# A change to a kernel

A Trainium2 kernel in raw Bass. Each change is traced through the code before it is run; then its result is given, and at the end why.

## The inputs

From the reference program:

~~~python
kernel_name = 'mk_xattn_seq_d2_seqx_r8_6b010e'
~~~

The reference program's inputs, by name, type and shape:

~~~text
x: float32 [64, 128, 160]
ctx_768: float32 [64, 77, 96]
L0_xattn_n1_g: float32 [160]
L0_xattn_n1_b: float32 [160]
L0_xattn_q1: float32 [160, 160]
L0_xattn_k1: float32 [160, 160]
L0_xattn_v1: float32 [160, 160]
L0_xattn_o1_w: float32 [160, 160]
L0_xattn_o1_b: float32 [160]
L0_xattn_n2_g: float32 [160]
L0_xattn_n2_b: float32 [160]
L0_xattn_q2: float32 [160, 160]
L0_xattn_k2: float32 [96, 160]
L0_xattn_v2: float32 [96, 160]
L0_xattn_o2_w: float32 [160, 160]
L0_xattn_o2_b: float32 [160]
L0_xattn_n3_g: float32 [160]
L0_xattn_n3_b: float32 [160]
L0_xattn_ff_w1: float32 [160, 1280]
L0_xattn_ff_b1: float32 [1280]
L0_xattn_ff_w2: float32 [640, 160]
L0_xattn_ff_b2: float32 [160]
L1_xattn_g1: float32 [160]
L1_xattn_be1: float32 [160]
L1_xattn_wq1: float32 [160, 1280]
L1_xattn_wk1: float32 [160, 1280]
L1_xattn_wv1: float32 [160, 1280]
L1_xattn_wo1: float32 [1280, 160]
L1_xattn_bo1: float32 [160]
L1_xattn_g2: float32 [160]
L1_xattn_be2: float32 [160]
L1_xattn_wq2: float32 [160, 1280]
L1_xattn_wk2: float32 [96, 1280]
L1_xattn_wv2: float32 [96, 1280]
L1_xattn_wo2: float32 [1280, 160]
L1_xattn_bo2: float32 [160]
L1_xattn_g3: float32 [160]
L1_xattn_be3: float32 [160]
L1_xattn_w_ff1: float32 [160, 1280]
L1_xattn_b_ff1: float32 [1280]
L1_xattn_w_ff2: float32 [640, 160]
L1_xattn_b_ff2: float32 [160]
~~~

## The kernel

This version passes the check below. Parts that the changes do not touch are left out, as marked.

~~~python
import numpy as np
import concourse.bass as bass
from concourse import mybir
from contextlib import ExitStack
F32 = mybir.dt.float32
F32R = mybir.dt.float32r
ALU = mybir.AluOpType
ACT = mybir.ActivationFunctionType
AX = mybir.AxisListType
P = 128
SEQS, TOK, D = 64, 128, 160
CTX_TOK, CTX_D = 77, 96
HEADS = 20
FF = 640
MAIN = 128
REM = D - MAIN
STACK = 3 * REM
GROUP = 4
GROUPS = HEADS // GROUP
PAIR = 2
PSTEPS = PAIR * GROUPS
QSTEPS = 2 * PSTEPS
PAIRS = SEQS // PAIR
# ... lines 24 to 29 stand in the diff
    return not isinstance(count, int) or count > 0
def address(engine, value):
    return value if isinstance(value, int) else engine.snap(value)
def clear(nc, semaphores):
    with nc.Block() as block:
        @block.sync
        def _(sp):
            for semaphore in semaphores:
                sp.sem_clear(semaphore)
class Machine:
    def __init__(self, nc):
        self.nc, self.stage_semaphores = nc, []
    def semaphore(self, ctx, name):
        self.stage_semaphores.append(ctx.enter_context(self.nc.semaphore(name)))
# ... lines 44 to 47 left out
class Norm:
    def __init__(self, m, ctx, tag, bank, done_reading):
        nc = m.nc
        sb = lambda name, shape, dt=F32: ctx.enter_context(nc.sbuf_tensor(f"{tag}_{name}", shape, dt))
        sem = lambda name: m.semaphore(ctx, f"{tag}_{name}")
        self.m, self.bank, self.done_reading = m, bank, done_reading
# ... lines 54 to 68 left out
        self.s_biased = sem("x_biased")
# ... lines 70 to 106 left out
    def gpsimd_bias(self, e, n, seq):
        nc, m = self.m.nc, self.m
        if due(n + 1):
            e.wait_ge(self.s_h, n + 1)
        nc.gpsimd.tensor_tensor(m.xpair(seq), m.xpair(seq), m.out_bias[:].unsqueeze(1).broadcast_to([P, PAIR, D]),
                                ALU.add).then_inc(self.s_biased, 1)
    def tensor_transpose(self, e, n):
# ... lines 114 to 121 left out
        for part in range(2):
            for a in range(PAIR):
                last = nc.tensor.transpose(self.bank[:, part * PAIR * P + a * P: part * PAIR * P + (a + 1) * P],
                                           self.h[:, a, part * P:(part + 1) * P], self.m.ident[:])
        last.then_inc(self.s_hT, 1)
    def scalar_affine(self, e, n, par, parts_used):
# ... lines 128 to 132 left out
        for part in range(2):
            nc.scalar.activation(self.y[:, part, :], self.bank[:, part * PAIR * P:(part + 1) * PAIR * P], ACT.Identity,
                                 bias=m.norm_cols[:, 2 * part + 1:2 * part + 2],
                                 scale=m.norm_cols[:, 2 * part:2 * part + 1]).then_inc(self.s_y, 1)
# ... lines 137 to 141 left out
        nc.scalar.copy(self.high[par][:], self.y[:, 0, :]).then_inc(self.s_high, 1)
        nc.scalar.copy(self.yhigh[:], self.y[:, 1, :]).then_inc(self.s_high, 1)
    def vector_split(self, e, n, par):
        nc, m = self.m.nc, self.m
        if due(n * 2 + 2):
            e.wait_ge(self.s_high, n * 2 + 2)
# ... lines 148 to 154 stand in the diff
        sem = lambda name: m.semaphore(ctx, f"{tag}_{name}")
        WIDE = 1280
        plain = [[sb(f"plain{i}{part}", [P, WIDE]) for part in range(2)] for i in range(len(jobs))]
        scaled = [sb(f"scaled{part}", [P, WIDE]) for part in range(2)]
        rem_high = sb("rem_high", [P, WIDE], F32R)
        s_load = [sem(f"load{i}") for i in range(len(jobs))]
        s_extra = sem("extra")
        s_x = sem("x_in")
        s_scaled = sem("scaled")
# ... lines 164 to 170 stand in the diff
        for i, (src, parts, cols, scale, thrice) in enumerate(jobs):
            for part in range(2 if src.shape[0] == D else 1):
                units.append((i, part, STACK if part else min(MAIN, src.shape[0]), thrice or scale != 1.0))
        @block.sync
        def _(sp):
            for i, (src, parts, cols, scale, thrice) in enumerate(jobs):
                rows = min(MAIN, src.shape[0])
                sp.dma_start(plain[i][0][0:rows, 0:cols], src[0:rows, :]).then_inc(s_load[i], 16)
                if src.shape[0] == D:
                    for c in range(3):
                        sp.dma_start(plain[i][1][c * REM:(c + 1) * REM, 0:cols], src[MAIN:D, :]).then_inc(s_load[i], 16)
            for dst, src in x_loads:
# ... lines 183 to 196 stand in the diff
            laid = rems = 0
            for u, (i, part, rows, first) in enumerate(units):
                src, (high, low, stack), cols, scale, thrice = jobs[i]
                wide = GROUPS * P if thrice else cols
                w = (scaled[part] if first else plain[i][part])[0:rows, 0:wide]
                laid += first
                if first:
                    act.wait_ge(s_scaled, laid)
                else:
                    act.wait_ge(s_load[i], 16 * (4 if src.shape[0] == D else 1))
                if part and rems:
                    act.wait_ge(s_rest, u - 1)
                rems += part
                nc.scalar.copy((rem_high if part else high)[0:rows, 0:wide], w).then_inc(s_high, 1)
            act.wait_ge(s_extra, 16 * len(extra_loads))
        @block.vector
        def _(dve):
            zeros = 0
            for u, (i, part, rows, first) in enumerate(units):
                src, (high, low, stack), cols, scale, thrice = jobs[i]
                wide = GROUPS * P if thrice else cols
                w = plain[i][part][0:rows, 0:cols]
                dve.wait_ge(s_load[i], 16 * (4 if src.shape[0] == D else 1))
                if first and u >= 2:
                    dve.wait_ge(s_rest, u - 1)
                if thrice:
                    t, dh = scaled[part][0:rows, 0:wide], cols // HEADS
                    nc.vector.memset(t, 0.0).then_inc(s_zero, 1)
                    zeros += 1
                    dve.wait_ge(s_zero, zeros)
                    nc.vector.tensor_scalar(
                        t.rearrange("p (h c) -> p h c", h=HEADS)[:, :, 0:3 * dh].rearrange("p h (c d) -> p h c d", c=3),
                        w.rearrange("p (h d) -> p h d", h=HEADS).unsqueeze(2).broadcast_to([rows, HEADS, 3, dh]),
                        scale, None, ALU.mult).then_inc(s_scaled, 1)
                    w = t
                elif first:
                    nc.vector.tensor_scalar(scaled[part][0:rows, 0:wide], w, scale, None, ALU.mult).then_inc(s_scaled, 1)
                    w = scaled[part][0:rows, 0:wide]
                dve.wait_ge(s_high, u + 1)
                if part:
                    nc.vector.scalar_tensor_tensor(
                        out=stack[0:rows, 0:wide], in0=rem_high[0:rows, 0:wide].bitcast(F32),
                        scalar=m.minus_last_row[0:rows, 0:1], in1=w, op0=ALU.mult, op1=ALU.add).then_inc(s_rest, 1)
                else:
                    nc.vector.tensor_tensor(low[0:rows, 0:wide], w, high[0:rows, 0:wide].bitcast(F32),
                                            ALU.subtract).then_inc(s_rest, 1)
def products(nc, out, pairs):
    for i, (stationary, moving) in enumerate(pairs):
        last = nc.tensor.matmul(out, stationary, moving, start=(i == 0), stop=(i == len(pairs) - 1))
    return last
def norm_loads(m, g, b, out_bias):
    loads = []
    for c, v in ((0, g), (1, b)):
        col = v.rearrange("(n a) -> n a", a=1)
# ... lines 251 to 254 left out
def attention(m, tag, dh, cross, g, b, wq, wk, wv, wo, bo, context, x_loads=()):
    nc = m.nc
    small = dh < 32
    NK = CTX_TOK if cross else TOK
    TILES = GROUPS if small else HEADS * dh // P
# ... lines 260 to 277 stand in the diff
        bank = lambda name: ctx.enter_context(nc.psum_tensor(f"{tag}_{name}_bank", [P, 512], F32))
        packed = small or cross
        scores_banks = ctx.enter_context(nc.psum_tensor(f"{tag}_scores_banks", [P, 2, 512], F32))
        SCORES_LAG = 1 if packed else 0
        def head_scores(k, j):
            bank, col = (k % 2, j * NK) if packed else (j % 2, (j // 2) * NK)
            return scores_banks[:, bank, col:col + NK]
        pt_bank, out_bank, qk_bank, v_bank, y_bank, h_bank = (bank(x) for x in ("pt", "out", "qk", "v", "y", "h"))
        s_ctx_high = sem("ctx_high")
        s_ctx_split = sem("ctx_split")
        norm = Norm(m, ctx, tag, h_bank, (lambda n: (s_ctx_split, n)) if cross else (lambda n: (s_ctx_split, 0)))
        if small:
            qstack = [sb(f"qstack{i}", [P, TILES, PAIR * P], F32R) for i in range(2)]
            kstack = sb("kstack", [P, TILES, PAIR * NK], F32R)
            kblocks = [sb(f"kblocks{i}", [P, TILES, PAIR, GROUP * NK], F32R) for i in range(2)]
# ... lines 293 to 307 stand in the diff
            ctx_low = [sb(f"ctx_low{i}", [P, PAIR * NK], F32R) for i in range(2)]
        s_ctx = [sem(f"ctx_in{i}") for i in range(2)]
        s_ctxT = sem("ctxT")
        s_scores = sem("scores")
        s_negmax = sem("negmax_ready")
        s_exp = sem("exp")
        s_rsums = sem("rsums_ready")
        s_probs = sem("probs_ready")
# ... lines 316 to 321 stand in the diff
        s_qkproj = sem("qkproj")
        s_qkhigh = sem("qkhigh")
        s_qk = sem("qk_ready")
        s_kblocks = [sem(f"kblocks{i}_ready") for i in range(2)]
# ... lines 326 to 332 stand in the diff
        number = lambda q, k: q * QSTEPS + k
        pair_of = lambda q, k: q * 2 + k // PSTEPS
        seq_of = lambda q, k: q * 4 + k // GROUPS
        def tile_at(q, k):
            s = k % PSTEPS
            if not live(pair_of(q, k) + 1, PAIRS):
                return None
            return s, (k // PSTEPS + 1) % 2, (pair_of(q, k) + 1) * PSTEPS + s
        def chunk_at(q, k):
            s = k % PSTEPS
            if not live(pair_of(q, k) + 1, PAIRS):
                return None
            if small:
                if s not in (GROUPS, GROUPS + 1):
                    return None
                a, c = s - GROUPS, 0
# ... lines 349 to 361 stand in the diff
            def step(q, k):
                n, ahead = number(q, k), pair_of(q, k) + 2
                if cross and k % PSTEPS == 0 and live(ahead, PAIRS):
                    par = (k // PSTEPS) % 2
                    source = context(address(sp, q * 4 + 2 * (k // PSTEPS) + 4))
                    if due(ahead - 1):
                        sp.wait_ge(s_ctxT, ahead - 1)
                    sp.dma_start(ctx_in[par][0:NK, :, :], source).then_inc(s_ctx[par], 16)
                if small and k % PSTEPS == GROUPS and live(ahead - 1, PAIRS):
                    par = (k // PSTEPS + 1) % 2
                    if isinstance(n, int) and n < 0:
                        sp.wait_ge(s_zero, len(zeroed))
                    if due((ahead - 1) * PSTEPS + GROUPS):
                        sp.wait_ge(s_qk, (ahead - 1) * PSTEPS + GROUPS)
                    for j in range(GROUP):
                        rows = slice(32 * j, 32 * j + 32)
                        sp.dma_start(kblocks[par][rows, :, :, j * NK:(j + 1) * NK].bitcast(F32),
                                     kstack[rows, :, :].bitcast(F32).rearrange("p t (a k) -> p t a k", a=PAIR)).then_inc(s_kblocks[par], 16)
            run(sp, step)
        @block.gpsimd
# ... lines 382 to 394 stand in the diff
                    nc.gpsimd.tensor_tensor(probs[i][:], probs[i][:], rsums[i][:].unsqueeze(2).broadcast_to([P, GROUP, NK]),
                                            ALU.mult).then_inc(s_probs, 1)
            run(pool, step)
        @block.scalar
        def _(act):
            def step(q, k):
                n, s, ahead = number(q, k), k % PSTEPS, pair_of(q, k) + 2
                tile = tile_at(q, k)
                if tile and small:
# ... lines 404 to 409 left out
                    nc.scalar.copy(qk_high[t % 2][:, 0:width], qk_bank[:, 0:width]).then_inc(s_qkhigh, 1)
                if live(n, STEPS):
                    i = k % 4
                    if due(n + 1):
                        act.wait_ge(s_negmax, n + 1)
# ... lines 415 to 422 stand in the diff
                    if due(r + 1):
                        act.wait_ge(s_qkproj, r + 1)
                    if due(n):
                        act.wait_ge(s_scores, n)
                    if cross:
                        if isinstance(n, int) and n < 0:
                            act.wait_ge(s_zero, len(zeroed))
                        nc.scalar.copy(qk[par][:, t, 0:PAIR * P], qk_bank[:, 0:PAIR * P])
                        for half in range(2):
                            rows = slice(half * dh, (half + 1) * dh)
                            last = nc.scalar.copy(
                                qk[par][rows, t, PAIR * P:].rearrange("p (a b k) -> p a b k", a=PAIR, b=2)[:, :, half, :],
                                qk_bank[rows, PAIR * P:PAIR * P + PAIR * NK].rearrange("p (a k) -> p a k", a=PAIR))
# ... lines 436 to 448 stand in the diff
                    if due(r + 1):
                        act.wait_ge(s_vproj, r + 1)
                    if due((pair_of(q, k) - 1) * PSTEPS + (a + 1) * GROUPS):
# ... lines 452 to 458 stand in the diff
                        nc.scalar.copy(v[slot][0:NK, c * GROUP:(c + 1) * GROUP, :],
                                       v_bank[0:NK, 0:VCH].rearrange("p (h d) -> p h d", h=GROUP)).then_inc(s_v, 1)
                if s == 4 and live(ahead, PAIRS):
                    norm.scalar_affine(act, ahead, (k // PSTEPS) % 2, (s_vproj, (ahead - 1) * VN))
                if cross and s == 6 and live(ahead, PAIRS):
# ... lines 464 to 466 left out
                    if due((ahead - 1) * VN):
                        act.wait_ge(s_vproj, (ahead - 1) * VN)
                    nc.scalar.copy(ctx_high[par][0:CTX_D, :], h_bank[0:CTX_D, 0:PAIR * NK]).then_inc(s_ctx_high, 1)
            run(act, step)
        @block.vector
        def _(dve):
            def step(q, k):
                n, s, ahead = number(q, k), k % PSTEPS, pair_of(q, k) + 2
                seq_ahead = q * 4 + 2 * (k // PSTEPS) + 4
                if s == 1 and live(ahead, PAIRS):
                    norm.wait_stats(dve, ahead)
                if live(n, STEPS):
                    if due(n + 1):
                        dve.wait_ge(s_scores, n + 1)
                    if due(n - 3):
                        dve.wait_ge(s_exp, n - 3)
                    if packed:
                        heads, best = scores_banks[:, k % 2, 0:GROUP * NK].rearrange("p (h k) -> p h k", h=GROUP), negmax[k % 4][:]
                    else:
                        heads = scores_banks[:, :, 0:2 * NK].rearrange("p b (c k) -> p b c k", c=2)
                        best = negmax[k % 4][:].rearrange("p (c b) -> p b c", b=2)
# ... lines 488 to 494 stand in the diff
                    if due(n - 4):
                        dve.wait_ge(s_probs, n - 4)
                    nc.vector.reciprocal(rsums[i][:], sums[i][:]).then_inc(s_rsums, 1)
                tile = tile_at(q, k)
                if tile and small:
# ... lines 500 to 502 left out
                    if s == 0:
                        if due(16 * GROUP * half(q, k)):
                            dve.wait_ge(s_kblocks[(par + 1) % 2], 16 * GROUP * half(q, k))
                    width = PAIR * NK if t < GROUPS else PAIR * P
                    stack, minus = (kstack, m.minus_last8) if t < GROUPS else (qstack[par], m.minus_low8)
# ... lines 508 to 534 stand in the diff
                    norm.vector_stats(dve, ahead, seq_ahead)
                if s == 2 and live(ahead, PAIRS):
                    norm.vector_h(dve, ahead, seq_ahead)
# ... lines 538 to 545 left out
            def half(q, k):
# ... lines 547 to 549 left out
        def _(pe):
            def step(q, k):
# ... lines 552 to 577 left out
                if tile:
# ... lines 579 to 590 left out
                    if not small or t >= GROUPS:
                        last = products(nc, qk_bank[:, 0:PAIR * P],
# ... lines 593 to 597 left out
                    elif cross:
                        ch, cl = ctx_high[tpar][0:CTX_D, :], ctx_low[tpar][0:CTX_D, :]
                        last = products(nc, kout, [(kh[0:CTX_D, cols], ch), (kh[0:CTX_D, cols], cl), (kl[0:CTX_D, cols], ch)])
# ... lines 601 to 613 stand in the diff
                    ca, c, slot, r = chunk
                    tpar = (k // PSTEPS + 1) % 2
                    if due(r):
                        pe.wait_ge(s_v, r)
                    cols = slice(c * VCH, (c + 1) * VCH)
                    vh, vl, vs = m.wparts[2]
                    if cross:
                        tok = slice(ca * NK, (ca + 1) * NK)
                        ch, cl = ctx_high[tpar][0:CTX_D, tok], ctx_low[tpar][0:CTX_D, tok]
                        last = products(nc, v_bank[0:NK, 0:VCH],
                                        [(ch, vh[0:CTX_D, cols]), (ch, vl[0:CTX_D, cols]), (cl, vh[0:CTX_D, cols])])
                    else:
                        tok = slice(ca * P, (ca + 1) * P)
                        hh, hl, hs = norm.high[tpar][:, tok], norm.low[tpar][:, tok], norm.stack[tpar][0:STACK, tok]
# ... lines 628 to 658 stand in the diff
                    norm.tensor_transpose(pe, ahead)
                if cross and s == 6 and live(ahead, PAIRS):
                    cpar = (k // PSTEPS) % 2
                    if due(ahead * 2 + 2):
                        pe.wait_ge(norm.s_y, ahead * 2 + 2)
                    pe.wait_ge(s_ctx[cpar], (q + (k // PSTEPS + 2) // 2 + 1) * 16 if cpar == 0 else (q + (k // PSTEPS + 1) // 2 + 1) * 16)
                    for b2 in range(PAIR):
                        last = nc.tensor.transpose(h_bank[0:CTX_D, b2 * NK:(b2 + 1) * NK], ctx_in[cpar][0:NK, b2, :], m.ident[0:NK, 0:NK])
                    last.then_inc(s_ctxT, 1)
            run(pe, step)
def feed_forward(m, tag, gelu, g, b, w1, b1, w2, b2, out=None):
    nc = m.nc
    TILES = FF // P
    bias1 = m.bias1
    loads = norm_loads(m, g, b, b2)
# ... lines 674 to 676 left out
    with ExitStack() as ctx:
        sb = lambda name, shape, dt=F32: ctx.enter_context(nc.sbuf_tensor(f"{tag}_{name}", shape, dt))
        sem = lambda name: m.semaphore(ctx, f"{tag}_{name}")
        bank = lambda name: ctx.enter_context(nc.psum_tensor(f"{tag}_{name}_bank", [P, 512], F32))
        up_bank = [bank(f"up{i}") for i in range(2)]
        y_bank = [[bank(f"y{i}{a}") for a in range(PAIR)] for i in range(2)]
        h_bank = bank("h")
        s_never = sem("unused")
        norm = Norm(m, ctx, tag, h_bank, lambda n: (s_never, 0))
# ... lines 686 to 691 left out
        s_resid = sem("resid")
        s_store = sem("store")
        ctx.callback(m.end_stage)
        block = ctx.enter_context(nc.Block())
        BODY = 2 * TILES
        number = lambda q, k: q * BODY + k
# ... lines 698 to 704 stand in the diff
                    step(q, k)
            for k in range(BODY + 4):
                step(QUADS - 1, k)
        @block.sync
        def _(sp):
            if out is None:
                return
            def step(q, k):
                n = number(q, k)
                if (k - 3) % TILES == TILES - 1 and live(n - 3, TOTAL):
                    seq = address(sp, q * 4 + 2 * ((k - 3) // TILES))
                    if due(pair_of(q, k - 3) + 1):
                        sp.wait_ge(s_resid, pair_of(q, k - 3) + 1)
                    sp.dma_start(out[bass.ds(seq, PAIR), :, :].rearrange("s p d -> p s d"), m.xpair(seq)).then_inc(s_store, 16)
            run(sp, step)
            sp.wait_ge(s_store, 16 * PAIRS)
# ... lines 721 to 732 stand in the diff
            def step(q, k):
                n, s, ahead = number(q, k), k % TILES, pair_of(q, k) + 1
                if live(n, TOTAL):
                    if due(n + 1):
                        act.wait_ge(s_up, n + 1)
                    if due(n - 1):
# ... lines 739 to 752 stand in the diff
                    if due(n + 1):
                        dve.wait_ge(s_gate, n + 1)
                    if due(n - 1):
                        dve.wait_ge(s_down, n - 1)
                    nc.vector.scalar_tensor_tensor(out=act_t[k % 2][:], in0=up_bank[k % 2][:, 0:PAIR * P],
                                                   scalar=bias1[:, s:s + 1], in1=gate[k % 2][:], op0=ALU.add,
                                                   op1=ALU.mult).then_inc(s_hidden, 1)
                if (k - 3) % TILES == TILES - 1 and live(n - 3, TOTAL):
                    seq, ypar = q * 4 + 2 * ((k - 3) // TILES), ((k - 3) // TILES) % 2
                    if due(n - 2):
                        dve.wait_ge(s_down, n - 2)
                    if due(pair_of(q, k - 3) + 1):
                        dve.wait_ge(norm.s_biased, pair_of(q, k - 3) + 1)
                    for a in range(PAIR):
                        xt = m.xs(seq, a)
                        last = nc.vector.tensor_tensor(xt, y_bank[ypar][a][:, 0:D], xt, ALU.add)
                    last.then_inc(s_resid, 1)
                if live(ahead, PAIRS):
                    if s == 0:
# ... lines 772 to 780 stand in the diff
            def step(q, k):
                n, s, ahead = number(q, k), k % TILES, pair_of(q, k) + 1
                par = (k // TILES) % 2
                if live(n, TOTAL):
                    if s == 0:
                        pe.wait_ge(norm.s_split, pair_of(q, k) + 1)
# ... lines 787 to 790 left out
                    for half in range(2):
                        cols = slice(half * FF + s * P, half * FF + (s + 1) * P)
                        last = products(nc, up_bank[k % 2][:, half * PAIR * P:(half + 1) * PAIR * P],
                                        [(wh[:, cols], hh), (wh[:, cols], hl), (wl[:, cols], hh), (ws[0:STACK, cols], hs)])
                    last.then_inc(s_up, 1)
                if live(n - 2, TOTAL):
# ... lines 797 to 799 left out
                    if t == 0:
                        if due(pair_of(q, k - 2) - 1):
                            pe.wait_ge(s_resid, pair_of(q, k - 2) - 1)
                    for a in range(PAIR):
# ... lines 804 to 810 stand in the diff
    m = Machine(nc)
    with ExitStack() as ctx:
        sb = lambda name, shape, dt=F32: ctx.enter_context(nc.sbuf_tensor(name, shape, dt))
        m.x = sb("x_tokens", [P, SEQS * D])
        m.wparts = [[sb(f"w{i}_{part}", [P, 1280], F32R) for part in ("high", "low", "stack")] for i in range(3)]
        m.wo = sb("w_out", [P, 10, D])
# ... lines 817 to 819 left out
        m.ident = sb("ident", [P, P])
# ... lines 821 to 836 left out
            def _(pool):
                made = [0]
                def link(instruction):
                    made[0] += 1
                    instruction.then_inc(s_pool, 1)
                    pool.wait_ge(s_pool, made[0])
                link(nc.gpsimd.memset(m.ident[:], 0.0))
                link(nc.gpsimd.affine_select(out=m.ident[:], in_=m.ident[:], compare_op=ALU.not_equal, fill=1.0, base=0,
                                             pattern=[[-1, P]], channel_multiplier=1))
                link(nc.gpsimd.memset(m.minus_half[:], -0.5))
                link(nc.gpsimd.memset(m.eps[:], EPS))
                for tile, row in ((m.minus_low_row, 1), (m.minus_last_row, 2)):
                    link(nc.gpsimd.memset(tile[:], 0.0))
                    link(nc.gpsimd.memset(tile[row * REM:(row + 1) * REM, :], -1.0))
                link(nc.gpsimd.memset(band[:], -1.0))
                for i in range(2):
                    lo = 8 * (i + 1)
                    link(nc.gpsimd.affine_select(out=band[:, i, :], in_=band[:, i, :], compare_op=ALU.is_ge, fill=0.0, base=-lo,
                                                 pattern=[[-32, GROUP]], channel_multiplier=1))
                    link(nc.gpsimd.affine_select(out=band[:, i, :], in_=band[:, i, :], compare_op=ALU.is_ge, fill=0.0,
                                                 base=lo + 7, pattern=[[32, GROUP]], channel_multiplier=-1))
            @block.vector
            def _(dve):
                dve.wait_ge(s_pool, 13)
                for i, tile in enumerate((m.minus_low8, m.minus_last8)):
                    nc.vector.tensor_reduce(out=tile[:], in_=band[:, i, :], axis=AX.X, op=ALU.add)
        x_in, c_in = A["x"], A["ctx_768"]
        context = lambda seq: c_in[bass.ds(seq, PAIR), :, :].rearrange("s p d -> p s d")
        CH = 4
        x_loads = [(m.x[:, i * CH * D:(i + 1) * CH * D].rearrange("p (s d) -> p s d", d=D),
                    x_in[i * CH:(i + 1) * CH, :, :].rearrange("s p d -> p s d")) for i in range(SEQS // CH)]
# ... lines 868 to 888 left out
~~~

## The check

Each version is built for the chip and then run in the instruction-level simulator with its race detector on. The run must end, and the outputs must be finite and agree with the reference within bounds. A version can fail by a data race, a semaphore race, a deadlock, NaN or inf, wrong values, a read of memory that it has not written, or a refusal by the build. The simulator fills memory that was never written with NaN and refuses most reads of bytes that still belong to an earlier tile.

## Change 1, to the kernel above

~~~diff
--- before.py
+++ after.py
@@ -24,6 +24,7 @@
 QUADS = SEQS // (2 * PAIR)
 STEPS = SEQS * GROUPS
 EPS = 1e-5
+MOVES = (1, 3)
 def live(value, total):
     return not isinstance(value, int) or 0 <= value < total
 def due(count):
@@ -148,7 +149,7 @@
         nc.vector.tensor_tensor(self.low[par][:], self.y[:, 0, :], self.high[par][:].bitcast(F32), ALU.subtract)
         nc.vector.scalar_tensor_tensor(out=self.stack[par][:], in0=self.yhigh[:].bitcast(F32), scalar=m.minus_low_row[:, 0:1],
                                        in1=self.y[:, 1, :], op0=ALU.mult, op1=ALU.add).then_inc(self.s_split, 1)
-def prepare_weights(m, tag, jobs, extra_loads, fills=(), x_loads=()):
+def prepare_weights(m, tag, jobs, extra_loads, x_loads=()):
     nc = m.nc
     with ExitStack() as ctx:
         sb = lambda name, shape, dt=F32: ctx.enter_context(nc.sbuf_tensor(f"{tag}_{name}", shape, dt))
@@ -164,7 +165,6 @@
         s_high = sem("high")
         s_rest = sem("rest")
         s_zero = sem("zero")
-        s_fill = sem("fill")
         ctx.callback(m.end_stage)
         block = ctx.enter_context(nc.Block())
         units = []
@@ -183,14 +183,8 @@
                 sp.dma_start(dst, src).then_inc(s_x, 16)
             if x_loads:
                 sp.wait_ge(s_x, 16 * len(x_loads))
-        @block.gpsimd
-        def _(pool):
-            for dst in fills:
-                nc.gpsimd.memset(dst, 0.0).then_inc(s_fill, 1)
         @block.scalar
         def _(act):
-            if fills:
-                act.wait_ge(s_fill, len(fills))
             with nc.allow_non_contiguous_dma(reason="small parameters, one value per partition"):
                 for dst, src in extra_loads:
                     act.dma_start(dst, src).then_inc(s_extra, 16)
@@ -260,18 +254,14 @@
     inner = HEADS * dh
     scale = float(dh) ** -0.5
     VCH = inner if small else inner // GROUPS
-    KD = CTX_D if cross else MAIN
     wo_tiles = m.wo[:, 0:TILES, :]
     loads = norm_loads(m, g, b, bo)
-    fills = []
     if small:
-        fills.append(wo_tiles)
-        for j in range(GROUP):
-            loads.append((m.wo[32 * j:32 * j + dh, 0:TILES, :], wo.rearrange("(g j d) n -> j d g n", g=GROUPS, j=GROUP)[j]))
+        loads += [(m.wo[0:MAIN, 0, :], wo[0:MAIN, :]), (m.wo[0:REM, 1, :], wo[MAIN:D, :])]
     else:
         loads.append((wo_tiles, wo.rearrange("(t p) n -> p t n", p=P)))
     prepare_weights(m, tag + "w", [(wq, m.wparts[0], inner, scale, small), (wk, m.wparts[1], inner, 1.0, small),
-                                   (wv, m.wparts[2], inner, 1.0, False)], loads, fills, x_loads)
+                                   (wv, m.wparts[2], inner, 1.0, False)], loads, x_loads)
     with ExitStack() as ctx:
         sb = lambda name, shape, dt=F32: ctx.enter_context(nc.sbuf_tensor(f"{tag}_{name}", shape, dt))
         sem = lambda name: m.semaphore(ctx, f"{tag}_{name}")
@@ -293,15 +283,19 @@
             qk_high = [sb(f"qk_high{i}", [P, 512], F32R) for i in range(2)]
         else:
             qk = [sb(f"qk{i}", [P, TILES, PAIR * P + PAIR * NK * (2 if cross else 1)]) for i in range(2)]
-        VW = 32 if small else dh
+        VW = dh + 1 if small else dh
+        T_LAG, V_LAG, Y_LAG = (2, 3, 6) if small else (3, 4, 5)
         v = [sb(f"v{i}", [P, HEADS, VW]) for i in range(4)]
         probs = [sb(f"probs{i}", [P, GROUP, NK]) for i in range(4)]
         negmax = [sb(f"negmax{i}", [P, GROUP]) for i in range(4)]
         sums = [sb(f"sums{i}", [P, GROUP]) for i in range(4)]
         rsums = [sb(f"rsums{i}", [P, GROUP]) for i in range(4)]
         probsT = [sb(f"probsT{i}", [P, GROUP, P]) for i in range(2)]
-        OT = 1 if small else 2
+        OT = 2
         outT = [sb(f"outT{i}", [P, OT * P]) for i in range(2)]
+        if small:
+            heads_out = sb("heads_out", [P, HEADS, dh])
+            out_rsums = sb("out_rsums", [P, HEADS, 1])
         if cross:
             ctx_in = [sb(f"ctx_in{i}", [P, PAIR, CTX_D]) for i in range(2)]
             ctx_high = [sb(f"ctx_high{i}", [P, PAIR * NK], F32R) for i in range(2)]
@@ -316,6 +310,8 @@
         s_pt = sem("pt")
         s_probsT = sem("probsT_ready")
         s_out = sem("heads_out")
+        s_divided = sem("divided")
+        s_outflip = sem("outflip")
         s_outT = sem("outT_ready")
         s_wo = sem("wo")
         s_resid = sem("resid")
@@ -326,7 +322,9 @@
         s_vproj = sem("vproj")
         s_v = sem("v_ready")
         s_zero = sem("zeroed")
-        zeroed = [t[:] for t in kblocks + v] if small else [t[:, :, PAIR * P:] for t in qk] if cross else []
+        zeroed = [t[:] for t in kblocks] if small else [t[:, :, PAIR * P:] for t in qk] if cross else []
+        s_ones = sem("ones")
+        flips = y_bank[:, 2 * P:4 * P]
         VN = PAIR if small else PSTEPS
         ctx.callback(m.end_stage)
         block = ctx.enter_context(nc.Block())
@@ -349,13 +347,18 @@
             else:
                 a, c = s // GROUPS, s % GROUPS
             return a, c, (2 * (k // PSTEPS + 1) + a) % 4, (pair_of(q, k) + 1) * VN + (a if small else s)
+        def scalar_moves(k):
+            return small and k % GROUPS in MOVES
+        def out_half(k):
+            half = ((k // GROUPS) % 2) * HEADS * VW
+            return out_bank[:, half:half + HEADS * VW].rearrange("p (h d) -> p h d", d=VW)
         def run(engine, step):
             for k in range(-2 * PSTEPS, QSTEPS):
                 step(0, k)
             with engine.Fori(1, QUADS - 1) as q:
                 for k in range(QSTEPS):
                     step(q, k)
-            for k in range(QSTEPS + 5):
+            for k in range(QSTEPS + 7):
                 step(QUADS - 1, k)
         @block.sync
         def _(sp):
@@ -382,13 +385,16 @@
         def _(pool):
             for t in zeroed:
                 nc.gpsimd.memset(t.bitcast(F32) if t.dtype == F32R else t, 0.0).then_inc(s_zero, 1)
+            if small:
+                for t in v:
+                    nc.gpsimd.memset(t[:], 1.0).then_inc(s_ones, 1)
             def step(q, k):
                 n, s, ahead = number(q, k), k % PSTEPS, pair_of(q, k) + 2
                 if s == 1 and live(ahead, PAIRS):
                     norm.gpsimd_rstd(pool, ahead)
                 if s == 3 and live(ahead, PAIRS):
                     norm.gpsimd_bias(pool, ahead, q * 4 + 2 * (k // PSTEPS) + 4)
-                if live(n - 1, STEPS):
+                if not small and live(n - 1, STEPS):
                     i = (k - 1) % 4
                     if due(n):
                         pool.wait_ge(s_rsums, n)
@@ -415,8 +421,12 @@
                     if due(n - 3):
                         act.wait_ge(s_pt, n - 3)
                     for j in range(GROUP):
-                        last = nc.scalar.activation(probs[i][:, j, :], head_scores(k, j), ACT.Exp,
-                                                    bias=negmax[i][:, j:j + 1], scale=1.0, accum_out=sums[i][:, j:j + 1])
+                        if small:
+                            last = nc.scalar.activation(probs[i][:, j, :], head_scores(k, j), ACT.Exp,
+                                                        bias=negmax[i][:, j:j + 1], scale=1.0)
+                        else:
+                            last = nc.scalar.activation(probs[i][:, j, :], head_scores(k, j), ACT.Exp,
+                                                        bias=negmax[i][:, j:j + 1], scale=1.0, accum_out=sums[i][:, j:j + 1])
                     last.then_inc(s_exp, 1)
                 if tile and not small:
                     t, par, r = tile
@@ -436,13 +446,20 @@
                         last.then_inc(s_qk, 1)
                     else:
                         nc.scalar.copy(qk[par][:, t, :], qk_bank[:, :]).then_inc(s_qk, 1)
-                if small and live(n - 3, STEPS):
-                    i = (k - 3) % 2
-                    if due(n - 2):
-                        act.wait_ge(s_out, n - 2)
-                    if due(n - 4):
-                        act.wait_ge(s_wo, n - 4)
-                    nc.scalar.copy(outT[i][:], out_bank[:, 0:OT * P]).then_inc(s_outT, 1)
+                if scalar_moves(k - T_LAG) and live(n - T_LAG, STEPS):
+                    if due(n - T_LAG + 1):
+                        act.wait_ge(s_pt, n - T_LAG + 1)
+                    if due(n - T_LAG - 1):
+                        act.wait_ge(s_out, n - T_LAG - 1)
+                    nc.scalar.copy(probsT[(k - T_LAG) % 2][0:NK, :, :], pt_bank[0:NK, :].rearrange("p (h k) -> p h k", h=GROUP))\
+                        .then_inc(s_probsT, 1)
+                if small and live(n - 5, STEPS) and (k - 5) % GROUPS == GROUPS - 1:
+                    seq = seq_of(q, k - 5)
+                    if due(seq + 1):
+                        act.wait_ge(s_outflip, seq + 1)
+                    if due(seq - 1):
+                        act.wait_ge(s_wo, seq - 1)
+                    nc.scalar.copy(outT[((k - 5) // GROUPS) % 2][:], flips).then_inc(s_outT, 1)
                 chunk = chunk_at(q, k)
                 if chunk:
                     a, c, slot, r = chunk
@@ -452,7 +469,7 @@
                         act.wait_ge(s_out, (pair_of(q, k) - 1) * PSTEPS + (a + 1) * GROUPS)
                     if small:
                         if isinstance(n, int) and n < 0:
-                            act.wait_ge(s_zero, len(zeroed))
+                            act.wait_ge(s_ones, len(v))
                         nc.scalar.copy(v[slot][0:NK, :, 0:dh], v_bank[0:NK, 0:inner].rearrange("p (h d) -> p h d", h=HEADS))\
                             .then_inc(s_v, 1)
                     else:
@@ -488,7 +505,7 @@
                     nc.vector.tensor_reduce(out=best, in_=heads, axis=AX.X, op=ALU.max, negate=True).then_inc(s_negmax, 1)
                 if s == 1 and live(ahead, PAIRS):
                     norm.vector_moments(dve, ahead)
-                if live(n - 1, STEPS):
+                if not small and live(n - 1, STEPS):
                     i = (k - 1) % 4
                     if due(n):
                         dve.wait_ge(s_exp, n)
@@ -508,27 +525,43 @@
                     nc.vector.scalar_tensor_tensor(out=stack[:, t % GROUPS, :], in0=qk_high[t % 2][:, 0:width].bitcast(F32),
                                                    scalar=minus[:, 0:1], in1=qk_bank[:, 0:width], op0=ALU.mult,
                                                    op1=ALU.add).then_inc(s_qk, 1)
-                if live(n - 2, STEPS):
-                    i = k % 2
-                    if due(n - 1):
-                        dve.wait_ge(s_pt, n - 1)
+                if small and live(n - V_LAG, STEPS) and (k - V_LAG) % GROUPS == GROUPS - 1:
+                    seq = seq_of(q, k - V_LAG)
+                    if due(n - V_LAG + 1):
+                        dve.wait_ge(s_out, n - V_LAG + 1)
+                    if due(seq):
+                        dve.wait_ge(s_divided, seq)
+                    nc.vector.reciprocal(out_rsums[:], out_half(k - V_LAG)[:, :, dh:VW]).then_inc(s_rsums, 1)
+                if not scalar_moves(k - T_LAG) and live(n - T_LAG, STEPS):
+                    i = (k - T_LAG) % 2
+                    if due(n - T_LAG + 1):
+                        dve.wait_ge(s_pt, n - T_LAG + 1)
+                    if due(n - T_LAG - 1):
+                        dve.wait_ge(s_out, n - T_LAG - 1)
+                    nc.vector.tensor_copy(probsT[i][0:NK, :, :], pt_bank[0:NK, :].rearrange("p (h k) -> p h k", h=GROUP))\
+                        .then_inc(s_probsT, 1)
+                if not small and live(n - 4, STEPS):
+                    i = (k - 4) % 2
                     if due(n - 3):
                         dve.wait_ge(s_out, n - 3)
-                    nc.vector.tensor_copy(probsT[i][0:NK, :, :], pt_bank[0:NK, :].rearrange("p (h k) -> p h k", h=GROUP))\
-                        .then_inc(s_probsT, 1)
-                if not small and live(n - 3, STEPS):
-                    i = (k - 3) % 2
-                    if due(n - 2):
-                        dve.wait_ge(s_out, n - 2)
-                    if due(n - 4):
-                        dve.wait_ge(s_wo, n - 4)
+                    if due(n - 5):
+                        dve.wait_ge(s_wo, n - 5)
                     nc.vector.tensor_copy(outT[i][:], out_bank[:, 0:OT * P]).then_inc(s_outT, 1)
-                if live(n - 4, STEPS) and (k - 4) % GROUPS == GROUPS - 1:
-                    seq = seq_of(q, k - 4)
-                    if due(n - 3):
-                        dve.wait_ge(s_wo, n - 3)
-                    if due(pair_of(q, k - 4) + 1):
-                        dve.wait_ge(norm.s_biased, pair_of(q, k - 4) + 1)
+                if small and live(n - 4, STEPS) and (k - 4) % GROUPS == GROUPS - 1:
+                    seq, gathered = seq_of(q, k - 4), out_half(k - 4)
+                    if due(seq + 1):
+                        dve.wait_ge(s_rsums, seq + 1)
+                    if due(seq):
+                        dve.wait_ge(s_outflip, seq)
+                    nc.vector.tensor_tensor(heads_out[:], gathered[:, :, 0:dh], out_rsums[:].broadcast_to([P, HEADS, dh]),
+                                            ALU.mult).then_inc(s_divided, 1)
+                if live(n - Y_LAG, STEPS) and (k - Y_LAG) % GROUPS == GROUPS - 1:
+                    seq = seq_of(q, k - Y_LAG)
+                    done = seq + 1 if small else n - Y_LAG + 1
+                    if due(done):
+                        dve.wait_ge(s_wo, done)
+                    if due(pair_of(q, k - Y_LAG) + 1):
+                        dve.wait_ge(norm.s_biased, pair_of(q, k - Y_LAG) + 1)
                     xt = m.x1(seq)
                     nc.vector.tensor_tensor(xt, y_bank[:, 0:D], xt, ALU.add).then_inc(s_resid, 1)
                 if s == 0 and live(ahead, PAIRS):
@@ -601,13 +634,13 @@
                     else:
                         last = products(nc, kout, [(kh[:, cols], hh), (kh[:, cols], hl), (kl[:, cols], hh), (ks[0:STACK, cols], hs)])
                     last.then_inc(s_qkproj, 1)
-                if live(n - 2, STEPS):
-                    if due(n - 1):
-                        pe.wait_ge(s_probs, n - 1)
-                    if due(n - 2):
-                        pe.wait_ge(s_probsT, n - 2)
+                if live(n - T_LAG, STEPS):
+                    if due(n - T_LAG + 1):
+                        pe.wait_ge(s_exp if small else s_probs, n - T_LAG + 1)
+                    if due(n - T_LAG):
+                        pe.wait_ge(s_probsT, n - T_LAG)
                     for j in range(GROUP):
-                        last = nc.tensor.transpose(pt_bank[0:NK, j * P:(j + 1) * P], probs[(k - 2) % 4][:, j, :], m.ident[:])
+                        last = nc.tensor.transpose(pt_bank[0:NK, j * P:(j + 1) * P], probs[(k - T_LAG) % 4][:, j, :], m.ident[:])
                     last.then_inc(s_pt, 1)
                 chunk = chunk_at(q, k)
                 if chunk:
@@ -628,31 +661,57 @@
                         last = products(nc, v_bank[:, 0:VCH],
                                         [(hh, vh[:, cols]), (hh, vl[:, cols]), (hl, vh[:, cols]), (hs, vs[0:STACK, cols])])
                     last.then_inc(s_vproj, 1)
-                if live(n - 3, STEPS):
-                    if due(n - 2):
-                        pe.wait_ge(s_probsT, n - 2)
+                if small and live(n - V_LAG, STEPS):
+                    g3, slot, gathered = (k - V_LAG) % GROUPS, ((k - V_LAG) // GROUPS) % 4, out_half(k - V_LAG)
+                    if due(n - V_LAG + 1):
+                        pe.wait_ge(s_probsT, n - V_LAG + 1)
+                    if g3 == 0:
+                        if due(seq_of(q, k - V_LAG) - 1):
+                            pe.wait_ge(s_divided, seq_of(q, k - V_LAG) - 1)
+                        pe.wait_ge(s_v, seq_of(q, k - V_LAG) + 1)
+                    for j in range(GROUP):
+                        last = nc.tensor.matmul(gathered[:, g3 * GROUP + j, :], probsT[(k - V_LAG) % 2][0:NK, j, :],
+                                                v[slot][0:NK, g3 * GROUP + j, :], start=True, stop=True)
+                    last.then_inc(s_out, 1)
+                if small and live(n - 5, STEPS) and (k - 5) % GROUPS == GROUPS - 1:
+                    seq = seq_of(q, k - 5)
+                    if due(seq + 1):
+                        pe.wait_ge(s_divided, seq + 1)
+                    if due(seq):
+                        pe.wait_ge(s_outT, seq)
+                    flat = heads_out[:].rearrange("p h d -> p (h d)")
+                    nc.tensor.transpose(flips[:, 0:P], flat[:, 0:MAIN], m.ident[:])
+                    nc.tensor.transpose(flips[0:REM, P:2 * P], flat[:, MAIN:D], m.ident[:]).then_inc(s_outflip, 1)
+                if small and live(n - 6, STEPS) and (k - 6) % GROUPS == GROUPS - 1:
+                    seq, flat = seq_of(q, k - 6), outT[((k - 6) // GROUPS) % 2]
+                    if due(seq + 1):
+                        pe.wait_ge(s_outT, seq + 1)
+                    if due(seq):
+                        pe.wait_ge(s_resid, seq)
+                    products(nc, y_bank[:, 0:D], [(flat[:, 0:P], m.wo[:, 0, :]), (flat[0:REM, P:2 * P], m.wo[0:REM, 1, :])])\
+                        .then_inc(s_wo, 1)
+                if not small and live(n - V_LAG, STEPS):
                     if due(n - 3):
-                        pe.wait_ge(s_outT, n - 3)
-                    g3, slot = (k - 3) % GROUPS, ((k - 3) // GROUPS) % 4
+                        pe.wait_ge(s_probsT, n - 3)
+                    if due(n - 4):
+                        pe.wait_ge(s_outT, n - 4)
+                    g3, slot = (k - 4) % GROUPS, ((k - 4) // GROUPS) % 4
                     if g3 == 0:
-                        if small:
-                            pe.wait_ge(s_v, seq_of(q, k - 3) + 1)
-                        else:
-                            pe.wait_ge(s_v, (seq_of(q, k - 3) + 1) * GROUPS)
+                        pe.wait_ge(s_v, (seq_of(q, k - 4) + 1) * GROUPS)
                     for j in range(GROUP):
-                        rows, col = (32 * j, 0) if small else (dh * (j % 2), j // 2)
+                        rows, col = dh * (j % 2), j // 2
                         last = nc.tensor.matmul(out_bank[rows:rows + VW, col * P:(col + 1) * P], v[slot][0:NK, g3 * GROUP + j, :],
-                                                probsT[(k - 3) % 2][0:NK, j, :], start=True, stop=True)
+                                                probsT[(k - 4) % 2][0:NK, j, :], start=True, stop=True)
                     last.then_inc(s_out, 1)
-                if live(n - 4, STEPS):
-                    g4 = (k - 4) % GROUPS
-                    if due(n - 3):
-                        pe.wait_ge(s_outT, n - 3)
+                if not small and live(n - 5, STEPS):
+                    g4 = (k - 5) % GROUPS
+                    if due(n - 4):
+                        pe.wait_ge(s_outT, n - 4)
                     if g4 == 0:
-                        if due(seq_of(q, k - 4)):
-                            pe.wait_ge(s_resid, seq_of(q, k - 4))
+                        if due(seq_of(q, k - 5)):
+                            pe.wait_ge(s_resid, seq_of(q, k - 5))
                     for t in range(OT):
-                        last = nc.tensor.matmul(y_bank[:, 0:D], outT[(k - 4) % 2][:, t * P:(t + 1) * P], m.wo[:, g4 * OT + t, :],
+                        last = nc.tensor.matmul(y_bank[:, 0:D], outT[(k - 5) % 2][:, t * P:(t + 1) * P], m.wo[:, g4 * OT + t, :],
                                                 start=(g4 == 0 and t == 0), stop=(g4 == GROUPS - 1 and t == OT - 1))
                     last.then_inc(s_wo, 1)
                 if s == 4 and live(ahead, PAIRS):
@@ -698,7 +757,7 @@
         pair_of = lambda q, k: q * 2 + k // TILES
         TOTAL = PAIRS * TILES
         def run(engine, step):
-            for k in range(-TILES, BODY):
+            for k in range(-2 * TILES, BODY):
                 step(0, k)
             with engine.Fori(1, QUADS - 1) as q:
                 for k in range(BODY):
@@ -721,12 +780,12 @@
         @block.gpsimd
         def _(pool):
             def step(q, k):
-                s, ahead = k % TILES, pair_of(q, k) + 1
+                s, ahead = k % TILES, pair_of(q, k) + 2
                 if live(ahead, PAIRS):
                     if s == 1:
                         norm.gpsimd_rstd(pool, ahead)
-                    if s == 2:
-                        norm.gpsimd_bias(pool, ahead, q * 4 + 2 * (k // TILES) + 2)
+                    if s == 4:
+                        norm.gpsimd_bias(pool, ahead, q * 4 + 2 * (k // TILES) + 4)
             run(pool, step)
         @block.scalar
         def _(act):
@@ -739,14 +798,14 @@
                         act.wait_ge(s_hidden, n - 1)
                     nc.scalar.activation(gate[k % 2][:], up_bank[k % 2][:, PAIR * P:], gelu,
                                          bias=bias1[:, TILES + s:TILES + s + 1], scale=1.0).then_inc(s_gate, 1)
-                if s == 2 and live(ahead, PAIRS):
+                if s == 1 and live(ahead, PAIRS):
                     norm.scalar_affine(act, ahead, (k // TILES + 1) % 2, (s_up, (ahead - 1) * TILES))
             run(act, step)
         @block.vector
         def _(dve):
             def step(q, k):
-                n, s, ahead = number(q, k), k % TILES, pair_of(q, k) + 1
-                seq_ahead = q * 4 + 2 * (k // TILES) + 2
+                n, s, ahead = number(q, k), k % TILES, pair_of(q, k) + 2
+                seq_ahead = q * 4 + 2 * (k // TILES) + 4
                 if s == 1 and live(ahead, PAIRS):
                     norm.wait_stats(dve, ahead)
                 if live(n, TOTAL):
@@ -772,9 +831,10 @@
                         norm.vector_stats(dve, ahead, seq_ahead)
                     if s == 1:
                         norm.vector_moments(dve, ahead)
+                    if s == 3:
                         norm.vector_h(dve, ahead, seq_ahead)
-                    if s == 3:
-                        norm.vector_split(dve, ahead, (k // TILES + 1) % 2)
+                if s == 2 and live(ahead - 1, PAIRS):
+                    norm.vector_split(dve, ahead - 1, (k // TILES + 1) % 2)
             run(dve, step)
         @block.tensor
         def _(pe):
@@ -804,7 +864,7 @@
                         last = nc.tensor.matmul(y_bank[ypar][a][:, 0:D], act_t[k % 2][:, a * P:(a + 1) * P], m.wo[:, t, :],
                                                 start=(t == 0), stop=(t == TILES - 1))
                     last.then_inc(s_down, 1)
-                if s == 2 and live(ahead, PAIRS):
+                if s == 0 and live(ahead, PAIRS):
                     norm.tensor_transpose(pe, ahead)
             run(pe, step)
 def build(nc, A, out):
~~~

### Trace

1. The hunks, in order.
- `MOVES = (1, 3)`: the groups whose `probsT` copy moves to ScalarE.
- `prepare_weights`: `fills`, `s_fill` and the GpSimd block go.
- `attention` loads: `KD` goes; small `wo` lands as `m.wo[0:MAIN, 0, :]` and `m.wo[0:REM, 1, :]`.
- `VW = dh + 1` for small, the lags, `OT = 2`, new `heads_out` and `out_rsums`.
- New `s_divided`, `s_outflip`, `s_ones`; `v` leaves `zeroed`; `flips = y_bank[:, 2 * P:4 * P]`.
- `scalar_moves`, `out_half`; tail becomes `QSTEPS + 7`.
- GpSimd: `v` set to 1.0; normalisation only when not small.
- ScalarE: no `accum_out` for small; `probsT` copy; `outT` copied from `flips`; wait on `s_ones`.
- VectorE: reciprocal of the ones column, division into `heads_out`, new lags, residual at `Y_LAG`.
- TensorE: lagged transposes, `gathered` matmuls, transposes into `flips`, a two-part `wo` product.
- `feed_forward`: longer prologue; norm stages move to other steps.

2. Weights and names. The product reads `m.wo[:, 0, :]` and `m.wo[0:REM, 1, :]`, exactly the bytes loaded, so the zero fill is not needed. `act.wait_ge(s_fill, ...)` guarded only that fill. `wo[MAIN:D, :]` and `flat[:, MAIN:D]` imply `inner = 160`, so `dh = 8`, `VW = 9`. Whether `KD` is used in the omitted TensorE lines cannot be seen; the printed ones use `CTX_D`.

3. `out_half`: `HEADS * VW = 180`, so the halves are columns 0:180 and 180:360 of 512, one bank. Each matmul has `start=True, stop=True`; clearing bits leaves earlier heads' data readable. Can VectorE read the bank while TensorE writes it? With GROUPS = 5, sequence 0 ends at index 4.
- Step 7: TensorE writes index 4, `s_out` = 5. VectorE waits `s_out >= 5` and runs the reciprocal, then copies `probsT` index 5 (group 0, not in `MOVES`).
- Step 8: TensorE writes index 5 into columns 180:360 after `s_probsT >= 6`; its `s_divided` wait is `seq - 1 = 0`, not due.
- Step 8 on VectorE: the `probsT` copy of index 6 is ScalarE's. The division reads columns 0:180 after `s_rsums >= 1` only.
- Step 9: TensorE writes index 6 after `s_probsT >= 7`, which ScalarE raises.

No printed wait separates the division from the writes of indices 5 and 6. The Trainium skill, "PSUM — Partial Sum Buffer", states that two engines in one bank and quadrant collide even at disjoint columns. This is a same-bank overlap with disjoint bytes. The reuse of the same half is closed: sequence 2 waits `s_divided >= 1`.

4. `probsT` with two producers on `s_probsT`. Copy m waits `s_pt >= m + 1`; transpose m waits `s_probsT >= m`. The copies therefore form a chain, and each count has one possible incrementer. Slot reuse is closed by `s_out >= n - T_LAG - 1`, that is matmul m − 2. `probs` reuse is closed by `act.wait_ge(s_pt, n - 3)`.

5. `v` ones column. GpSimd writes all four tiles; the first ScalarE copy waits `s_ones >= 4` when `n < 0`, and TensorE reads after `s_v`. Column 8 stays 1.0, so it yields the row sums.

6. What does the `outT` copy read? `flips` is 128 partitions by columns 256:512 of `y_bank`. TensorE writes at step 9:
- `flips[:, 0:P]`, all 128 partitions of columns 256:384;
- `flips[0:REM, P:2 * P]`, partitions 0:32 of columns 384:512.

ScalarE then runs `nc.scalar.copy(outT[...][:], flips)` over the whole range. Partitions 32:128 of columns 384:512 have no writer: the only other printed write to `y_bank` is `y_bank[:, 0:D]`, columns 0:160. `y_bank` is allocated anew in each `attention` call, so earlier stages did not write these bytes under this name. The load `x_loads` and the `small` branch indicate the kernel uses this path, though the calls are in omitted lines. At step 9 for sequence 0, after `s_outflip >= 1`, the copy reads 96 × 128 fp32 values never written. It does so on every schedule. TensorE later reads only `flat[0:REM, P:2 * P]`, so the values would not reach the output; the fault is the read itself.

7. Other `y_bank` traffic. Transposes of sequence 1 (step 14) wait `s_divided >= 2` and `s_outT >= 1`. The residual read of sequence 0 (step 10) precedes division 1 (step 13) on the VectorE queue, three steps of waits apart, with no direct wait. The `wo` product (step 10) waits `s_outT >= seq + 1` and `s_resid >= seq`, and the residual waits `s_wo >= seq + 1`. These counts agree per sequence. `heads_out` reuse is closed by `s_outflip >= seq`, `out_rsums` reuse by `s_divided >= seq`.

8. Not small. Transpose m at step m + 3, value matmul m + 4, `wo` product m + 5. With m = n − 4: `s_probsT >= m + 1`, `s_outT >= m`; VectorE copy waits `s_out >= m + 1`, `s_wo >= m − 1`. These are the old waits shifted by one. Exp at step n waits `s_pt >= n - 3`, transpose n − 4 issued at step n − 1, so no cycle forms. The last index is 19 in the final quad; 19 + 6 = 25 lies within `range(27)`.

9. `feed_forward`. For pair 0: statistics at k = −10, moments and rstd at −9, `vector_h` at −7, bias at −6 after `s_h >= 1`. TensorE and ScalarE keep `ahead = pair + 1`: transpose at k = −5, affine at −4, split at −3 through `ahead - 1`. Parity `(k // TILES + 1) % 2` gives 0 at k = −3, and step 0 reads `par = 0`. Overwrite of `h` for pair 1 at k = −2 follows the split on VectorE; the inner waits of `vector_h` are left out.

10. Weighing. The read in step 6 is certain, occurs at step 9 of the first small attention, and touches PSUM bytes with no writer in that tensor. The overlap in step 3 arises at steps 8 and 9, but on disjoint bytes, and its report depends on timing and bank-level tracking; it ranks second. The forecast is a refused read of unwritten `y_bank` bytes in the `outT` copy, with a NaN report on that copy as a further alternative.

Verdict before the run: it reads memory that it has not written, or goes out of bounds (chance of passing: 14 in 100).

### Result

The version failed with a data race.

~~~text
PsumBankConflict: PSUM bank conflict (core 0): DVE READ(a0_out_bank) and the earlier PE WRITE(a0_out_bank) both use PSUM bank 3, partitions 0-31, and nothing orders them: the earlier instruction is PE instruction #165 and engine DVE is only synchronized with PE instructions through #157.
Prior Instruction I-2300 :  PE Matmult out=[dt.float32@a0_out_bank_set+207:[[512, 128], [1, 9]]] in=[dt.float32@a0_v1_set+27:[[180, 128], [1, 9]], dt.float32@a0_probsT1_set+384:[[512, 128], [1, 128]]] start_tensor_calc=True stop_tensor_calc=True tile_size=(128, 128) tile_position=(0, 0)  update:S[a0_heads_out]++1
Current Instruction I-1384 : DVE TensorTensor wait:S[a0_rsums_ready]>=1 out=[dt.float32@a0_heads_out_set:[[160, 128], [1, 160]]] in=[dt.float32@a0_out_bank_set:[[512, 128], [9, 20], [1, 8]], dt.float32@a0_out_rsums_set:[[20, 128], [1, 20], [0, 8]]] op=AluOpType.mult  update:S[a0_divided]++1
~~~

## Trying a fix

Step 3 found this: PE #165 writes columns 207:216 of `a0_out_bank` (index 5, head 3) while the division waits only `s_rsums >= 1`, synchronized through #157. The group-0 `s_divided` wait must rise to `seq`. Step 6's unwritten `flips` read needs a narrower copy too.

~~~diff
--- before.py
+++ after.py
@@ -460,5 +460,7 @@
                     if due(seq - 1):
                         act.wait_ge(s_wo, seq - 1)
-                    nc.scalar.copy(outT[((k - 5) // GROUPS) % 2][:], flips).then_inc(s_outT, 1)
+                    flat = outT[((k - 5) // GROUPS) % 2]
+                    nc.scalar.copy(flat[:, 0:P], flips[:, 0:P])
+                    nc.scalar.copy(flat[0:REM, P:2 * P], flips[0:REM, P:2 * P]).then_inc(s_outT, 1)
                 chunk = chunk_at(q, k)
                 if chunk:
@@ -667,6 +669,6 @@
                         pe.wait_ge(s_probsT, n - V_LAG + 1)
                     if g3 == 0:
-                        if due(seq_of(q, k - V_LAG) - 1):
-                            pe.wait_ge(s_divided, seq_of(q, k - V_LAG) - 1)
+                        if due(seq_of(q, k - V_LAG)):
+                            pe.wait_ge(s_divided, seq_of(q, k - V_LAG))
                         pe.wait_ge(s_v, seq_of(q, k - V_LAG) + 1)
                     for j in range(GROUP):
~~~

Sequence 1 now starts writing only after division 0, so both VectorE reads of the bank are enclosed. At step 8 the division needs nothing that TensorE issues after its own step 8 transposes, so the printed waits form no cycle. The two `outT` copies match what is written and later read. Residual 0 precedes division 1 on VectorE, which orders the `flips` writes behind it. The left-out waits on `scores_banks` and in `Norm` remain the main risk. Chance of passing: 82 in 100.

The patched version passed the check.

The run confirms that the raised `s_divided` wait removes the reported conflict and that no other is reported; the patched version was not run on a chip. It cures the fault, but gives up the overlap that `out_half` offered: a sequence's value matmuls no longer start before the previous division, so one half would do. The split `outT` copy matches what is written, but no run tested it alone. The printed lines show no further place to mend; the left-out waits on `scores_banks` and in `Norm` could not be traced, and for them only the passing check speaks.

## Why change 1 failed

The deciding rule is stated by the Trainium skill, "PSUM — Partial Sum Buffer": two engines must be kept apart per bank and quadrant, even at disjoint columns. On a chip, an overlap in time raises `PSUM_COLLISION` and can return wrong data to the reader.

In the original kernel `pe.wait_ge(s_outT, n - 3)` kept TensorE off the bank until ScalarE had copied the previous result out.

The trace in hindsight. Step 3 found the exact pair, with correct counts; step 10 ranked it wrongly: "its report depends on timing and bank-level tracking; it ranks second". The message names a PSUM bank conflict and gives as its ground that "nothing orders them", although the two column ranges are disjoint, so the missing wait suffices.

Step 10 also never ordered the two faults. The `outT` copy waits `s_outflip` ≥ 1; the `flips` transposes that raise it wait `s_divided` ≥ 1, which the division raises, and stand at step 9 on TensorE, after the step 8 matmuls. Both conflicting accesses therefore come before the read of step 6 on every schedule, and no run shows how that read would be reported.

Step 7 left open a residual read and later transposes in `y_bank` "with no direct wait". They are ordered all the same: the transposes of sequence 1 wait `s_divided` ≥ 2, and division 1 follows residual 0 on the VectorE queue. The patched version leaves that place as it was and passes.

To carry over. When a change double-buffers a PSUM result as two column ranges of one bank, look for an order between each reader of one range and the TensorE writes into the other on the same quadrants. A direct wait or a chain of waits and queue order will do; where nothing orders the two, count it as a conflict. With two faults found, follow the semaphore chain to see which must come first.
